# A change to a kernel

A Trainium2 kernel in raw Bass. Each change is traced through the code before it is run; then its result is given, and at the end why.

## The inputs

From the reference program:

~~~python
kernel_name = 'mk_gnn_resnorm_d2_gnn_r8_e5a633'
~~~

The reference program's inputs, by name, type and shape:

~~~text
x: float32 [6250, 256]
src: int32 [100000]
dst: int32 [100000]
L0_gnn_weight: float32 [512, 256]
L0_gnn_bias: float32 [256]
L1_gnn_W_gc: float32 [256, 256]
L1_gnn_b_gc: float32 [256]
L1_gnn_W_res: float32 [256, 256]
L1_gnn_b_res: float32 [256]
L1_gnn_Wg: float32 [256, 64]
L1_gnn_bg: float32 [64]
L1_gnn_w1: float32 [64, 256, 512]
L1_gnn_b1: float32 [64, 512]
L1_gnn_w2: float32 [64, 512, 256]
L1_gnn_b2: float32 [64, 256]
L1_gnn_gamma: float32 [256]
L1_gnn_beta: float32 [256]
~~~

## The kernel

This version passes the check below. Parts that the changes do not touch are left out, as marked.

~~~python
from contextlib import ExitStack
import concourse.bass as bass
from concourse import mybir
F32 = mybir.dt.float32
BF16 = mybir.dt.bfloat16
I32 = mybir.dt.int32
I16 = mybir.dt.int16
U8 = mybir.dt.uint8
F16 = mybir.dt.float16
U32 = mybir.dt.uint32
ALU = mybir.AluOpType
ACT = mybir.ActivationFunctionType
AX = mybir.AxisListType.X
P = 128
QUAD = 4
ROW = QUAD * P
WIN = 128
GROUP = 8
WINS = GROUP // QUAD
# ... lines 20 to 28 left out
SEVEN = 7
# ... lines 30 to 34 left out
def ds(start, size):
    return slice(start, start + size) if isinstance(start, int) else bass.ds(start, size)
def wait_count(eng, sem, count):
    if not isinstance(count, int) or count > 0:
        eng.wait_ge(sem, count)
def dense_plan():
    first, tile = [], 0
# ... lines 42 to 44 left out
    groups, used = [], [0, 0, 0]
# ... lines 46 to 61 left out
def in_pairs(eng, tiles, body):
    body(0, [0, 1])
    with eng.Fori(1, tiles // 2) as j:
        body(j, [2 * j, 2 * j + 1])
    if tiles % 2:
        body(tiles // 2, [tiles - 1])
def in_sevens(eng, tiles, body):
    n = tiles // SEVEN
    body(0, list(range(SEVEN)))
    with eng.Fori(1, n - 1) as j:
        body(j, [SEVEN * j + b for b in range(SEVEN)])
    body(n - 1, [SEVEN * (n - 1) + b for b in range(SEVEN)])
def gnn_kernel(nc, x, src, dst, w0, bias0, w_gc, b_gc, w_res, b_res, w_gate, b_gate,
               w1, b1, w2, b2, gamma, beta, out):
    N, D = x.shape
    EDGES = src.shape[0]
    NE, _, H = w1.shape
    DC = D // P
    HC = H // P
    NT = -(-N // P)
    LAST = N - (NT - 1) * P
    NWIN = -(-EDGES // (2 * GROUP * P)) * 2 * WINS
    ET = QUAD * NWIN
    IT = ET // (2 * GROUP)
    assert IT == NT and NT % 2 == 1 and NT % SEVEN == 0 and D == 2 * P and NE <= P
    TD, groups = dense_plan()
# ... lines 88 to 120 left out
        for st in range(ST + 1):
# ... lines 122 to 132 left out
    NG7 = NT // SEVEN
    CH = -(-NWIN // P)
    LASTROWS = NWIN - (CH - 1) * P
# ... lines 136 to 142 stand in the diff
    h_d = nc.dram_tensor("h_scratch", (NT * P, D), F32).ap()
# ... lines 144 to 150 stand in the diff
        def sem(name):
            return ctx.enter_context(nc.semaphore(name))
        acc = sb("acc", [P, DC, ACCW], F32)
        X = sb("X", [P, NT, D], F32)
        Y = sb("Y", [P, NT, D], F32)
# ... lines 156 to 163 left out
        gath = sb("gath", [P, 2, GROUP, D], F32)
# ... lines 165 to 173 left out
        iota_lo = sb("iota_lo", [P, P], BF16)
        iota_hi = sb("iota_hi", [P, NT], BF16)
# ... lines 176 to 190 stand in the diff
        HISTB = [banks[2][:, NT * k:NT * (k + 1)] for k in range(2)]
# ... lines 192 to 204 left out
        rows = yflat[0:1, 4 * cols + 8 * ET:]
# ... lines 206 to 210 left out
        gflat = gath[:, :, :, :].rearrange("p a k d -> p (a k d)")
        aflat = acc[:, :, :].rearrange("p c n -> p (c n)")
        at = [0]
        def carve(flat, n, pattern=None, dt=F32, **dims):
            a = flat[:, at[0]:at[0] + n]
            at[0] += n
            if dt is not F32:
                a = a.bitcast(dt)
            return a.rearrange(pattern, **dims) if pattern else a
# ... lines 220 to 229 left out
        at[0] = 4 * D + 2 * D
        G = SEVEN
        logit = carve(gflat, G * NE, "p (t e) -> p t e", t=G)
        top8 = carve(gflat, 8 * G, "p (t e) -> p t e", t=G)
# ... lines 234 to 236 left out
        before = carve(gflat, NE // 2, dt=BF16)
        both_sum = carve(gflat, NE)
        rank = carve(gflat, 2 * G)
# ... lines 240 to 246 stand in the diff
            .rearrange("p (t k e) -> p t k e", t=G, k=2)
        iota_e = carve(gflat, NE)
# ... lines 249 to 256 left out
        at[0] = 0
        w1_s = carve(aflat, 2 * DC * H, "p (b c h) -> p b c h", b=2, c=DC)
        w2_s = carve(aflat, 2 * HC * D, "p (b c d) -> p b c d", b=2, c=HC)
        b2_s = carve(aflat, 2 * D, "p (b d) -> p b d", b=2)
        xg_s = carve(aflat, 2 * D, "p (b d) -> p b d", b=2)
        xgT = carve(aflat, 2 * D, "p (b c n) -> p b c n", b=2, c=DC)
        hT = carve(aflat, 2 * H, "p (b c n) -> p b c n", b=2, c=HC)
# ... lines 264 to 281 stand in the diff
        at[0] = GROUP * D
        iota_far = carve(gflat, FARW)
# ... lines 284 to 290 left out
        const_set = sem("const_set")
# ... lines 292 to 307 left out
        dense_done = sem("dense_done")
        ys_stored = sem("ys_stored")
        y_back = sem("y_back")
        x_biased = sem("x_biased")
        table_fill = sem("table_fill")
        spacer = sem("spacer")
        pairs_done = sem("pairs_done")
        onehot_ready = sem("onehot_ready")
        hist_ready = sem("hist_ready")
# ... lines 317 to 319 left out
        x_in = [sem(f"x_in{k}") for k in range(SEVEN)]
        x_turned = sem("x_turned")
        xT_ready = sem("xT_ready")
        prep_mm = sem("prep_mm")
        prep_done = sem("prep_done")
        xs_ready = sem("xs_ready")
        bias1_ready = sem("bias1_ready")
        bias1_in = sem("bias1_in")
        hist_read = sem("hist_read")
        sqrt_done = sem("sqrt_done")
        norms_done = sem("norms_done")
        norms_ready = sem("norms_ready")
        sums_final = sem("sums_final")
# ... lines 333 to 336 left out
        far_mm = [sem(f"far_mm{k}") for k in range(2)]
# ... lines 338 to 344 stand in the diff
        sums_used = sem("sums_used")
# ... lines 346 to 351 left out
        rsqrt_asked = sem("rsqrt_asked")
        x2_ready = sem("x2_ready")
        x2_kept = sem("x2_kept")
        x2_stored = sem("x2_stored")
# ... lines 356 to 360 left out
        slots_ready = sem("slots_ready")
        route_step = sem("route_step")
# ... lines 363 to 367 left out
        bid_full = [sem(f"bid_full{b}") for b in range(2)]
        w1_full = [sem(f"w1_full{b}") for b in range(2)]
        w2_full = [sem(f"w2_full{b}") for b in range(2)]
        gid_step = sem("gid_step")
# ... lines 372 to 377 left out
        gelu_done = sem("gelu_done")
        mm2_done = sem("mm2_done")
        yo_ready = sem("yo_ready")
# ... lines 381 to 388 stand in the diff
        sq_ready = sem("sq_ready")
        var_mm = sem("var_mm")
        last_in = sem("last_in")
# ... lines 392 to 399 left out
        def spaced_wait(eng, s, count):
            if isinstance(count, int):
                wait_count(eng, s, count)
            else:
                eng.wait_ge(s, count)
                eng.sem_inc(spacer, 1)
        def parts(tiles):
            if isinstance(tiles[-1], int) and tiles[-1] == NT - 1:
                return [(0, 2, P, 0), (2, 2, P, 1), (4, 2, P, 2), (6, 1, LAST, 3)]
            return [(0, 2, P, 0), (2, 2, P, 1), (4, 3, P, 2)]
        def tile_rows(d, first, n, rows):
            return d[ds(first, n * rows), :].rearrange("(t p) d -> p t d", p=rows)
        def bcast(vec, n=P):
            return vec.rearrange("(a n) -> a n", a=1).to_broadcast([n, vec.shape[0]])
        def load_w2(eng, e, b, cond=None):
            eng.dma_start(w2_s[:, b, :, :], w2[ds(e, 1), :, :].rearrange(
                "a (c p) d -> p (a c) d", p=P), cond=cond).then_inc(w2_full[b], 16)
            eng.dma_start(b2_s[:, b, :], b2[ds(e, 1), :].to_broadcast([P, D]), cond=cond
                         ).then_inc(w2_full[b], 16)
# ... lines 419 to 423 left out
        def _(sp):
# ... lines 425 to 430 left out
            for vec, t, loaded in ((src, srcI, src_in), (dst, dstI, dst_in)):
                tv = t.rearrange("p (c e) -> p c e", c=CH)
                sp.dma_start(tv[0:n_full, CH - 1, :], vec[(CH - 1) * P * ROW:FULL * ROW]
                             .rearrange("(p e) -> p e", e=ROW)).then_inc(loaded, 16)
# ... lines 435 to 441 stand in the diff
            w0v = w0.rearrange("(c p) n -> p c n", p=P)
            load_x(0, SEVEN)
            sp.dma_start(w0_s[:, 0:DC, :], w0v[:, 0:DC, :]).then_inc(weights_in, 16)
            sp.dma_start(bias_s[:, :], bcast(bias0)).then_inc(weights_in, 16)
            sp.dma_start(wg_s[:, :, :], w_gate.rearrange("(c p) n -> p c n", p=P)).then_inc(weights_in, 16)
            sp.dma_start(bg_s[:, :], bcast(b_gate)).then_inc(weights_in, 16)
# ... lines 448 to 450 left out
            sp.dma_start(X[0:LAST, NT - 1, :], x[P * (NT - 1):N, :]).then_inc(x_in[SEVEN - 1], 16)
# ... lines 452 to 465 left out
            sp.dma_start(bias2_s[:, :], bcast(b_res)).then_inc(bias1_in, 16)
            sp.wait_ge(x_biased, NT)
            sp.dma_start(bias_s[:, :], bcast(b_gc)).then_inc(bias1_in, 16)
            sp.wait_ge(sums_mm, NT)
            sp.dma_start(w0_s[:, 0:DC, :], w_res.rearrange("(c p) n -> p c n", p=P)).then_inc(weights1_in, 16)
            def store_h(_, tiles):
                for first, n, _, k in parts(tiles):
                    sp.wait_ge(h_ready, tiles[first] + n)
# ... lines 474 to 479 left out
            load_back(1)
# ... lines 481 to 496 stand in the diff
                sp.dma_start(b1r_s[0:HC, b, :], b1[ds(e, 1), :].rearrange(
# ... lines 498 to 500 left out
            for b in range(2):
# ... lines 502 to 512 stand in the diff
            load_w1(e, 0, fresh)
# ... lines 514 to 520 stand in the diff
                    load_w1(e, 1 - b, fresh)
            for b in range(2):
                spaced_wait(sp, yo_stored[b], 16 * pairs)
                spaced_wait(sp, bid_full[b], 16 * (pairs + 2))
                spaced_wait(sp, w1_full[b], 32 * (pairs + 2 - b))
                spaced_wait(sp, w2_full[b], 32 * (pairs + 1))
# ... lines 527 to 536 stand in the diff
                    sp.wait_ge(out_ready, tiles[first] + n)
                    sp.dma_start(tile_rows(out, P * tiles[first], n, rows), X[0:rows, ds(tiles[first], n), :]
                                 ).then_inc(out_stored[k], 16)
            in_sevens(sp, NT, store_out)
            for k in range(4):
                sp.wait_ge(out_stored[k], 16 * (NG7 if k < 3 else 1))
        @block.gpsimd
        def _(pool):
            pool.memset(X[:, NT - 1, :], 1.0).then_inc(pads_set, 1)
# ... lines 546 to 548 left out
            pool.memset(ident[:, :], 0.0).then_inc(const_set, 1)
            pool.memset(ones_f[:, :], 1.0).then_inc(const_set, 1)
            pool.iota(iota_w[:, :], pattern=[[1, WIN]], base=0, channel_multiplier=0,
                      allow_small_or_imprecise_dtypes=True).then_inc(const_set, 1)
            pool.iota(iota_lo[:, :], pattern=[[1, P]], base=0, channel_multiplier=0,
                      allow_small_or_imprecise_dtypes=True).then_inc(const_set, 1)
            pool.iota(iota_code[:, :], pattern=[[1, CODES]], base=0, channel_multiplier=0,
                      allow_small_or_imprecise_dtypes=True).then_inc(const_set, 1)
            pool.iota(iota_hi[:, :], pattern=[[1, NT]], base=0, channel_multiplier=0,
                      allow_small_or_imprecise_dtypes=True).then_inc(const_set, 1)
            pool.wait_ge(const_set, 1)
# ... lines 560 to 568 stand in the diff
                    half, k = t // GROUP % 2, t % GROUP
# ... lines 570 to 573 left out
                    pool.indirect_dma_start(
                        out=gath[:, half, k, :], out_offset=None, in_=table,
                        in_offset=bass.IndirectOffsetOnAxis(ap=idx_t[:, TD + t:TD + t + 1], axis=0),
                    ).then_inc(gath_full[half * GROUP + k], 16)
            def far_gathers(L, table):
                pool.wait_ge(acc_step, acc_final[L])
                beyond = pool.value_load(flag_s[0:1, 0:1], min_val=0, max_val=ET * P)
                with pool.If(beyond > 0):
                    pool.iota(iota_far, pattern=[[1, FARW]], base=0, channel_multiplier=0,
                              allow_small_or_imprecise_dtypes=True).then_inc(far_const, 1)
# ... lines 584 to 610 left out
            pool.iota(iota_b, pattern=[[1, BL]], base=0, channel_multiplier=0,
                      allow_small_or_imprecise_dtypes=True).then_inc(route_const, 1)
# ... lines 613 to 618 left out
            pool.affine_select(out=upper, in_=upper, compare_op=ALU.is_gt, fill=0.0, base=0,
                               pattern=[[1, P]], channel_multiplier=-1).then_inc(route_const, 1)
            pool.affine_select(out=upto, in_=upto, compare_op=ALU.is_ge, fill=0.0, base=0,
                               pattern=[[1, NE]], channel_multiplier=-1).then_inc(route_const, 1)
            def store_slots(_, groups):
                for b, g in enumerate(groups):
                    spaced_wait(pool, slots_ready, g + 1)
                    for t in range(G):
# ... lines 627 to 642 stand in the diff
# ... lines 643 to 646 left out
            def blocks(j):
                for b in range(2):
                    blk = 2 * j + b
# ... lines 650 to 665 stand in the diff
            def scale_y(_, tiles):
# ... lines 667 to 671 left out
        def _(act):
# ... lines 673 to 686 left out
            def keep_panels(st):
                n = first_panel[st]
                code = QUAD * first_unit[st]
                for w, _, unit_parts in units_at[st]:
                    for slot, _, tiles, _, last in unit_parts:
                        code += tiles
                        if last:
# ... lines 694 to 699 left out
# ... lines 700 to 710 stand in the diff
                    if st + 1 < NT:
                        if (st + 1) % SEVEN == 0:
                            act.wait_ge(x_in[(st + 1) // SEVEN], 32 if st + 1 == NT - SEVEN else 16)
# ... lines 714 to 719 left out
            act.activation(rdeg[:, RS_OUT, :], rdeg[:, TMP, :], ACT.Sqrt).then_inc(sqrt_done, 1)
            act.wait_ge(sums_final, 1)
            def stage_first(i):
                spaced_wait(act, sums_mm, i - 1)
# ... lines 724 to 755 left out
            def stage_sums(tiles):
                for b, i in enumerate(tiles):
                    spaced_wait(act, sums_mm, NT + i - 1)
                    act.activation(sums_s[:, b, :, :], acc[:, :, ds(P * i, P)], ACT.Copy
                                   ).then_inc(sums_staged[b], 1)
            def keep_x2(tiles):
                for b, i in enumerate(tiles):
                    act.wait_ge(x2_turned, i + 1)
                    act.activation(x2T[:, b, :, :], banks[2 + b][:, 0:D].rearrange("p (c n) -> p c n", c=DC),
                                   ACT.Copy).then_inc(x2T_ready, 1)
                for b, i in enumerate(tiles):
                    spaced_wait(act, x2_ready, i + 1)
                    act.activation(Y[:, ds(i, 1), :].rearrange("p a d -> p (a d)"), x2_s[:, b, :], ACT.Copy
# ... lines 769 to 785 stand in the diff
# ... lines 786 to 792 left out
            def hidden(j):
                for b in range(2):
# ... lines 795 to 797 left out
                    spaced_wait(act, yo_ready, blk + 1)
# ... lines 799 to 802 left out
            def square_y(_, tiles):
                for b, i in enumerate(tiles):
                    spaced_wait(act, var_mm, i + 1 - SEVEN)
                    spaced_wait(act, centred, i + 1)
# ... lines 807 to 815 stand in the diff
            pe.wait_ge(const_set, 7)
            for n, (t, made) in enumerate(((srcF, 1), (srcF, 1), (dstF, 2), (dstF, 2))):
# ... lines 818 to 904 left out
            def step(L, st):
                e = hist_first[st] if L == 0 else HU + first_unit[st]
                if L == 0:
                    pe.wait_ge(hist_ready, e + 1)
                    degrees(e)
                    e += 1
                n = TD * L + QUAD * first_unit[st]
                p = NPAN * L + first_panel[st]
                lo, hi = slices_at[st][1:]
                chunks = 1 + sum(len(unit[2]) for unit in units_at[st])
                k = 1
                dense(L, st, lo, lo + (hi - lo) // chunks)
                for _, _, unit_parts in units_at[st]:
                    pe.wait_ge(hist_ready, e + 1)
                    for part in unit_parts:
                        build(L, n, p, e, part)
                        p += part[4]
                        dense(L, st, lo + (hi - lo) * k // chunks, lo + (hi - lo) * (k + 1) // chunks)
                        k += 1
                    if L == 0:
                        degrees(e)
                    n += QUAD
                    e += 1
                if st < NT:
                    turn_x(L, st)
                if L == 0:
                    pe.wait_ge(hist_ready, e + 1)
                    degrees(e)
                sums(L, st)
                if st < NT:
                    prep(L, st)
# ... lines 936 to 950 left out
                def body(pair, tiles):
                    for b, i in enumerate(tiles):
                        pe.wait_ge(sums_staged[b], L * ((NT + 1 - b) // 2) + pair + 1)
                        wait_count(pe, x2_ready if L else sums_used, i - 1)
                        for c in range(DC):
                            last = pe.matmul(banks[b][:, 0:D], sums_s[:, b, c, :], w[:, c0 + c, :],
                                             start=(c == 0), stop=(c == DC - 1))
                        last.then_inc(sums_mm, 1)
# ... lines 959 to 1040 left out
            def product2(blk, n_before, b):
                wait_count(pe, yo_ready, blk - 1)
                pe.wait_ge(w2_full[b], 32 * (n_before + 1))
# ... lines 1044 to 1057 left out
                    product2(blk, j, b)
# ... lines 1059 to 1076 stand in the diff
            def link(ins):
                steps[0] += 1
                ins.then_inc(dve_step, 1)
                dve.wait_ge(dve_step, steps[0])
# ... lines 1081 to 1085 left out
            dve.sem_inc(tabs_made, 1)
            dve.wait_ge(dst_in, 3 * 16)
            link(v.tensor_copy(dstF, dstI))
            dve.sem_inc(tabs_made, 1)
            link(v.tensor_reduce(wmin, dstF.rearrange("p (c e) -> p c e", c=2 * CH), AX, ALU.min))
            link(v.tensor_scalar(wmin, wmin, float(N - 1), None, ALU.min))
            dve.sem_inc(tabs_made, 1)
# ... lines 1093 to 1137 left out
            dve.sem_inc(tabs_made, 1)
# ... lines 1139 to 1144 left out
            link(v.tensor_copy(lohi_t[:, 2, :], dstN.bitcast(I32)))
            dve.wait_ge(flag_summed, 1)
            link(v.tensor_copy(flag_s[:, :], banks[1][0:1, 0:1]))
            dve.sem_inc(win_set, 1)
            dve.wait_ge(weights_in, 4 * 16)
            dve.wait_ge(const_set, 8)
            def one_hots(L, st):
                g = ST * L + st
                if g >= 2:
                    dve.wait_ge(pairs_done, GROUP // 2 * (g - 1))
                v.tensor_tensor(onehot[:, st % 2, :, :],
                                iota_w[:, :].unsqueeze(1).to_broadcast([P, GROUP, WIN]),
                                rel_t[:, GROUP * st:GROUP * (st + 1)].unsqueeze(2)
                                .to_broadcast([P, GROUP, WIN]), ALU.is_equal).then_inc(onehot_ready, 1)
# ... lines 1159 to 1307 left out
            def row_norm(roots):
                me, ve, mo, vo = (stats[:, :, k] for k in (1, 2, 4, 5))
                v.tensor_tensor(row_t[:, SUM, :], me, mo, ALU.add)
                v.tensor_tensor(row_t[:, VAR, :], ve, vo, ALU.add)
                link(v.tensor_tensor(row_t[:, DIFF, :], me, mo, ALU.subtract))
                link(v.tensor_tensor(row_t[:, DIFF, :], row_t[:, DIFF, :], row_t[:, DIFF, :], ALU.mult))
                link(v.scalar_tensor_tensor(row_t[:, VAR, :], row_t[:, DIFF, :], D / 4.0, row_t[:, VAR, :],
                                            ALU.mult, ALU.add))
                link(v.tensor_scalar(row_t[:, VAR, :], row_t[:, VAR, :], 1.0 / D, LN_EPS, ALU.mult, ALU.add))
                dve.sem_inc(rsqrt_asked, 1)
                dve.wait_ge(sqrt_done, roots)
                link(v.reciprocal(row_t[:, RSTD, :], row_t[:, RSTD, :]))
                link(v.scalar_tensor_tensor(row_t[:, NMR, :], row_t[:, SUM, :], -0.5, row_t[:, RSTD, :],
                                            ALU.mult, ALU.mult))
# ... lines 1322 to 1334 left out
            def step1(st):
                u = first_unit[st]
                code = TD + QUAD * u
                for k, (w, t, unit_parts) in enumerate(units_at[st]):
                    src_one_hots(u + k, t)
                    code_one_hots(1, u + k, t)
                    if k == 0:
# ... lines 1342 to 1346 left out
                        else:
                            for j in range(4):
                                dve.wait_ge(h_stored[j], 16 * (NG7 if j < 3 else 1))
# ... lines 1350 to 1362 left out
            add_windows(1, ST - 1)
# ... lines 1364 to 1370 stand in the diff
                    wait_count(dve, x2_turned, i - 1)
# ... lines 1372 to 1375 left out
            def step(g, n, ins, spaced=False):
                ins.then_inc(route_step, 1)
                (spaced_wait if spaced else wait_count)(dve, route_step, STEPS * g + n)
            def choose(g, half):
                dve.wait_ge(logit_mm, G * (g + 1))
                step(g, 1, v.tensor_tensor(
                    logit, banks[4 + half][:, 0:G * NE].rearrange("p (t e) -> p t e", t=G),
                    bg_s[:, :].unsqueeze(1).to_broadcast([P, G, NE]), ALU.add), spaced=True)
# ... lines 1384 to 1389 stand in the diff
            def mark(g):
                step(g, 4, v.tensor_copy(top2f.rearrange("p (t k) -> p t k", k=2), top8i[:, :, 0:2]))
# ... lines 1392 to 1398 stand in the diff
                    step(g, 7, v.tensor_tensor(both[0:LAST, G - 1, :], pick[0:LAST, G - 1, 0, :],
                                               pick[0:LAST, G - 1, 1, :], ALU.add))
                else:
                    dve.sem_inc(route_step, 1)
                    step(g, 7, v.tensor_tensor(both, pick[:, :, 0, :], pick[:, :, 1, :], ALU.add))
                dve.sem_inc(both_ready, 1)
            def place(s, g, half):
# ... lines 1406 to 1411 left out
                v.tensor_reduce(both_sum, both.rearrange("p t e -> p e t"), AX, ALU.add)
                v.scalar_tensor_tensor(slotf, top2f, float(CAP), rank, ALU.mult, ALU.add)
# ... lines 1414 to 1422 stand in the diff
                for q in range(0, n, 2):
# ... lines 1424 to 1437 left out
                if len(groups) == 1:
                    choose(2 * s, 0)
                    mark(2 * s)
# ... lines 1441 to 1448 stand in the diff
            link(v.tensor_scalar(cnt[0:NE, 1:2].bitcast(I32), cnt[0:NE, 1:2].bitcast(I32), 7, None,
                                 ALU.arith_shift_right))
            link(v.tensor_copy(cnt[0:NE, 2:3], cnt[0:NE, 1:2].bitcast(I32)))
            dve.sem_inc(blk_step, 1)
# ... lines 1453 to 1455 left out
            dve.sem_inc(blk_step, 1)
# ... lines 1457 to 1470 left out
            link(v.tensor_tensor(blk_new[:, 2:BL], blk_row[0:1, 1, 2:BL], blk_row[0:1, 0, 2:BL], ALU.mult))
            link(v.tensor_scalar(cnt[0:1, 4:5], banks[2][0:1, 0:1], 3.0, 1.0, ALU.max, ALU.add))
# ... lines 1473 to 1492 stand in the diff
                v.tensor_copy(xgT[:, b, :, :], banks[b][:, 0:D].rearrange("p (c n) -> p c n", c=DC)
                              ).then_inc(xgT_ready, 1)
            def copy_b1(blk, b):
                dve.wait_ge(b1_turned, blk + 1)
                wait_count(dve, gelu_done, HC * (blk - 1) if not isinstance(blk, int) or blk > 1 else 0)
                v.tensor_copy(b1T[:, b, :], banks[b][:, D:D + HC]).then_inc(b1T_ready, 1)
            def blocks(j):
                for b in range(2):
                    blk = 2 * j + b
# ... lines 1502 to 1512 stand in the diff
            copy_xT(1, 1)
            row_ids(2, 1, 0)
            copy_b1(0, 0)
# ... lines 1516 to 1534 stand in the diff
                for b, i in enumerate(tiles):
                    v.tensor_tensor(Y[:, ds(i, 1), :], Y[:, ds(i, 1), :], mean_s.unsqueeze(1), ALU.subtract
                                    ).then_inc(centred, 1)
            in_sevens(dve, NT, centre)
# ... lines 1539 to 1545 stand in the diff
            dve.sem_inc(scale_ready, 1)
            def final_sum(group, tiles):
# ... lines 1548 to 1551 left out
                for b, i in enumerate(tiles):
                    dve.wait_ge(beta_added, i + 1)
                    if b < BY_POOL:
                        dve.wait_ge(scaled, BY_POOL * group + b + 1)
                    else:
                        dve.wait_ge(own_scaled, own * group + b - BY_POOL + 1)
                    v.tensor_tensor(X[:, ds(i, 1), :], X[:, ds(i, 1), :], Y[:, ds(i, 1), :], ALU.add
                                    ).then_inc(summed, 1)
                for b, i in enumerate(tiles):
                    spaced_wait(dve, summed, i + 1)
                    v.bn_stats(stats[:, ds(i, 1), :].rearrange("p a s -> p (a s)"),
# ... lines 1563 to 1569 stand in the diff
# ... lines 1570 to 1595 left out
~~~

## The check

Each version is built for the chip and then run in the instruction-level simulator with its race detector on. The run must end, and the outputs must be finite and agree with the reference within bounds. A version can fail by a data race, a semaphore race, a deadlock, NaN or inf, wrong values, a read of memory that it has not written, or a refusal by the build. The simulator fills memory that was never written with NaN and refuses most reads of bytes that still belong to an earlier tile. The race detector takes semaphore waits and drains, with what follows from them, as order. Queue order serves between TensorE's matmuls and transposes, except in the row-tile case below; on another engine it does not order a compute instruction's write after an earlier compute instruction's read, whatever the distance. It also counts as data races, when nothing orders them, two engines on one PSUM bank and 32-partition quadrant, reads included; two matmuls from different row tiles of one tiling mode into one bank and quadrant; and two Pool instructions in which different Q7 cores both read or both write the same 16 partitions, the cores being counted from each operand's start partition. A wait on an engine's compute instruction covers its earlier compute instructions. Most reads of SBUF or PSUM bytes last written under another tensor's name are refused, padding included.

## Change 1, to the kernel above

~~~diff
--- before.py
+++ after.py
@@ -136,7 +136,7 @@
     ACCW = NT * P + WIN - 16
     assert ACCW >= N + WIN and ACCW >= NT * P
     ASSIGN = 2 * N
-    YROWS = 2 * NT * P
+    YROWS = (NT + 1) * P
     SLOTS = NE * CAP
     MAXBLK = NE + ASSIGN // P
     BL = -(-(MAXBLK + 8) // 8) * 8
@@ -144,7 +144,7 @@
     x2_d = nc.dram_tensor("x2_scratch", (NT * P, D), F32).ap()
     y_d = nc.dram_tensor("y_scratch", (YROWS, D), F32).ap()
     y01_d = nc.dram_tensor("y01_scratch", (NT * P, D), F32).ap()
-    slot_d = nc.dram_tensor("slot_scratch", (SLOTS + P, 1), I32).ap()
+    slot_d = nc.dram_tensor("slot_scratch", (SLOTS + P, 2), I32).ap()
     with ExitStack() as ctx:
         def sb(name, shape, dt):
             return ctx.enter_context(nc.sbuf_tensor(name, shape, dt))
@@ -176,15 +176,15 @@
         bias_s = sb("bias_s", [P, D], F32)
         bias2_s = sb("bias2_s", [P, D], F32)
         ys = bias2_s
-        zero_s = sb("zero_s", [P, D], F32)
+        beta_s = sb("beta_s", [P, D], F32)
         bg_s = sb("bg_s", [P, NE], F32)
         rdeg = sb("rdeg", [P, 6, NT], F32)
         DEG_IN, DEG_OUT, R_IN, RS_IN, RS_OUT, TMP = range(6)
         flag_s = sb("flag_s", [1, 1], I32)
         small = sb("small", [P, 8], F32)
         ones_f = sb("ones_f", [P, P], F32)
-        ids_t = sb("ids_t", [P, NT, 2], I32)
-        vals_t = sb("vals_t", [P, NT, 2], F32)
+        ids_t = sb("ids_t", [P, NT], I32)
+        pad_row = sb("pad_row", [P, 1], F32)
         blk_n = sb("blk_n", [1, 1], I32)
         banks = [ctx.enter_context(nc.psum_tensor(f"bank{i}", [P, 512], F32)) for i in range(8)]
         WINB = banks[0:2]
@@ -240,7 +240,11 @@
         slotf = carve(gflat, 2 * G)
         overf = carve(gflat, 2 * G)
         slot_s = carve(gflat, 4 * G, "p (b t k) -> p b t k", b=2, t=G, dt=I32)
-        ids_s = carve(gflat, 4 * G, "p (b t k) -> p b t k", b=2, t=G, dt=I32)
+        entry_f = carve(gflat, 8 * G, "p (b t k e) -> p b t k e", b=2, t=G, k=2)
+        entry_s = gflat[:, at[0] - 8 * G:at[0]].bitcast(I32).rearrange("p (b t k e) -> p b t k e", b=2, t=G, k=2)
+        gap = carve(gflat, 2 * G, "p (b t) -> p b t", b=2)
+        odds = carve(gflat, 2 * G, "p (b t) -> p b t", b=2)
+        den = carve(gflat, G)
         pick = oh_lo[:, :, :, :, :].rearrange("p a s t n -> p (a s t n)").bitcast(F32)[:, 0:2 * G * NE] \
             .rearrange("p (t k e) -> p t k e", t=G, k=2)
         prod = onehot[:, :, :, :].rearrange("p a k w -> p (a k w)")[:, 0:2 * G * NE] \
@@ -264,18 +268,17 @@
         yo_s = carve(aflat, 2 * D, "p (b d) -> p b d", b=2)
         b1r_s = carve(aflat, 2 * P, "p (b n) -> p b n", b=2)
         b1T = carve(aflat, 2 * HC, "p (b c) -> p b c", b=2)
-        bids_all = carve(aflat, BL, dt=I32)
+        gates_all = carve(aflat, 2 * BL, "p (n e) -> p n e", e=2)
+        bids_all = aflat[:, at[0] - 2 * BL:at[0]].bitcast(I32).rearrange("p (n e) -> p n e", e=2)
         bids_s = carve(aflat, 2, dt=I32)
         gid_s = carve(aflat, 2, dt=I32)
-        tmp_s = carve(aflat, 4)
-        ya_s = carve(aflat, SEVEN * D, "p (b d) -> p b d", b=SEVEN)
-        yb_s = carve(aflat, SEVEN * D, "p (b d) -> p b d", b=SEVEN)
-        sq_s = ya_s
+        b2g_s = carve(aflat, 2 * D, "p (b d) -> p b d", b=2)
+        sq_s = carve(aflat, SEVEN * D, "p (b d) -> p b d", b=SEVEN)
         mean_s = carve(aflat, D)
         scale_s = carve(aflat, D)
         bn_s = carve(aflat, 2 * D, "p (b d) -> p b d", b=2)
         assert at[0] <= DC * ACCW
-        fill = gath[:, 1, :, :].rearrange("p k d -> p (k d)")[:, 0:(SLOTS + P) // P].bitcast(I32)
+        fill = gath[:, 1, :, :].rearrange("p k d -> p (k d)")[:, 0:2 * (SLOTS + P) // P].bitcast(I32)
         FARW = 448
         NFAR = NT * P // FARW
         assert NFAR * FARW == NT * P and FARW <= 512 and FARW <= GROUP * WIN
@@ -338,7 +341,10 @@
         far_step = [sem(f"far_step{k}") for k in range(2)]
         fill_set = sem("fill_set")
         slots_cleared = sem("slots_cleared")
-        y_cleared = sem("y_cleared")
+        y_begun = sem("y_begun")
+        gap_ready = sem("gap_ready")
+        odds_ready = sem("odds_ready")
+        b2g_ready = sem("b2g_ready")
         deg_ready = sem("deg_ready")
         sums_staged = [sem(f"sums_staged{b}") for b in range(2)]
         sums_mm = sem("sums_mm")
@@ -381,8 +387,6 @@
         yo_stored = [sem(f"yo_stored{b}") for b in range(2)]
         experts_done = sem("experts_done")
         y_full = [sem(f"y_full{k}") for k in range(4)]
-        ya_added = sem("ya_added")
-        yb_added = sem("yb_added")
         mean_mm = sem("mean_mm")
         mean_ready = sem("mean_ready")
         centred = sem("centred")
@@ -435,7 +439,7 @@
                 sp.dma_start(tv[n_full:n_full + 1, CH - 1, 0:REST],
                              vec[FULL * ROW:EDGES].rearrange("(p e) -> p e", p=1)
                              ).then_inc(loaded, 16)
-            sp.wait_ge(fill_set, 2)
+            sp.wait_ge(fill_set, 1)
             sp.dma_start(slot_d.rearrange("(p s) a -> p (s a)", p=P), fill).then_inc(slots_cleared, 16)
             def load_x(k, n):
                 sp.dma_start(X[:, SEVEN * k:SEVEN * k + n, :], tile_rows(x, P * SEVEN * k, n, P)).then_inc(x_in[k], 16)
@@ -481,16 +485,19 @@
             def store_x2(_, tiles):
                 for b, i in enumerate(tiles):
                     sp.wait_ge(x2_kept, i + 1)
-                    sp.dma_start(x2_d[ds(P * i, P), :], Y[:, ds(i, 1), :].rearrange("p a d -> p (a d)")
-                                 ).then_inc(x2_stored, 16)
+                    for d, stored in ((x2_d, x2_stored), (y_d, y_begun)):
+                        sp.dma_start(d[ds(P * i, P), :], Y[:, ds(i, 1), :].rearrange("p a d -> p (a d)")
+                                     ).then_inc(stored, 16)
             in_pairs(sp, NT, store_x2)
+            sp.dma_start(y_d[NT * P:YROWS, :], Y[:, 0, :]).then_inc(y_begun, 16)
             sp.wait_ge(blocks_ready, 1)
             pairs = sp.value_load(blk_n[0:1, 0:1], min_val=2, max_val=(BL - 8) // 2)
             for b in range(2):
                 sp.wait_ge(slots_stored[b], 32 * G * ((NG7 + 1 - b) // 2))
             def load_ids(blk, b):
                 first = sp.value_load(blk_s[0:1, ds(blk, 1)], min_val=0, max_val=SLOTS)
-                sp.dma_start(bids_all[:, ds(blk, 1)], slot_d[ds(first, P), :]).then_inc(bid_full[b], 16)
+                sp.dma_start(bids_all[:, ds(blk, 1), :].rearrange("p a e -> p (a e)"), slot_d[ds(first, P), :]
+                             ).then_inc(bid_full[b], 16)
             def load_w1(e, b, cond=None):
                 sp.dma_start(w1_s[:, b, :, :], w1[ds(e, 1), :, :].rearrange(
                     "a (c p) h -> p (a c) h", p=P), cond=cond).then_inc(w1_full[b], 16)
@@ -502,11 +509,10 @@
                 e = sp.value_load(blk_e[0:1, b:b + 1], min_val=0, max_val=NE - 1)
                 load_w1(e, b)
                 load_w2(sp, e, b)
-            sp.wait_ge(y_cleared, 16 * NT)
             sp.dma_start(bias2_s[:, :], bcast(gamma)).then_inc(last_in, 16)
-            sp.dma_start(zero_s[:, :], bcast(beta)).then_inc(last_in, 16)
+            sp.dma_start(beta_s[:, :], bcast(beta)).then_inc(last_in, 16)
             for blk in (2, 3):
-                sp.wait_ge(gid_step, 3 * (blk - 1))
+                sp.wait_ge(gid_step, blk - 1)
                 load_ids(blk, blk % 2)
             e, fresh = weights_of(sp, 2)
             sp.wait_ge(mm1_done, HC)
@@ -514,7 +520,7 @@
             with sp.Fori(0, pairs) as j:
                 for b in range(2):
                     blk = 2 * j + b
-                    spaced_wait(sp, gid_step, 3 * (blk + 3))
+                    spaced_wait(sp, gid_step, blk + 3)
                     load_ids(blk + 4, b)
                     e, fresh = weights_of(sp, blk + 3)
                     spaced_wait(sp, mm1_done, HC * (blk + 2))
@@ -527,10 +533,7 @@
             def load_y(_, tiles):
                 for first, n, rows, k in parts(tiles):
                     i = tiles[first]
-                    wait_count(sp, yb_added, i + n - SEVEN)
-                    for y_s, row in ((ya_s, P * i), (yb_s, N + P * i)):
-                        sp.dma_start(y_s[0:rows, first:first + n, :], tile_rows(y_d, row, n, rows)
-                                     ).then_inc(y_full[k], 16)
+                    sp.dma_start(Y[0:rows, ds(i, n), :], tile_rows(y_d, P * i, n, rows)).then_inc(y_full[k], 16)
             in_sevens(sp, NT, load_y)
             def store_out(_, tiles):
                 for first, n, rows, k in parts(tiles):
@@ -560,9 +563,9 @@
             pool.affine_select(out=ident[:, :], in_=ident[:, :], compare_op=ALU.not_equal, fill=1.0,
                                base=0, pattern=[[-1, P]], channel_multiplier=1).then_inc(const_set, 1)
             pool.memset(fill, ASSIGN).then_inc(fill_set, 1)
-            pool.memset(zero_s[:, :], 0.0).then_inc(fill_set, 1)
-            pool.iota(ids_t[:, :, :], pattern=[[P, NT], [N, 2]], base=0, channel_multiplier=1
-                      ).then_inc(const_set, 1)
+            pool.iota(ids_t[:, :], pattern=[[P, NT]], base=0, channel_multiplier=1).then_inc(const_set, 1)
+            pool.iota(pad_row[:, :], pattern=[[0, 1]], base=NT * P, channel_multiplier=1,
+                      allow_small_or_imprecise_dtypes=True).then_inc(const_set, 1)
             pool.wait_ge(slots_cleared, 16)
             def layer(L, table):
                 for t in range(ET - TD):
@@ -627,16 +630,16 @@
                         rows = LAST if isinstance(g, int) and G * g + t == NT - 1 else P
                         for k in range(2):
                             pool.indirect_dma_start(
-                                out=slot_d, in_=ids_s[0:rows, b, t, k:k + 1], in_offset=None,
+                                out=slot_d, in_=entry_s[0:rows, b, t, k, :], in_offset=None,
                                 out_offset=bass.IndirectOffsetOnAxis(ap=slot_s[0:rows, b, t, k:k + 1], axis=0),
                                 bounds_check=SLOTS - 1, oob_is_err=False).then_inc(slots_stored[b], 16)
             in_pairs(pool, NG7, store_slots)
             pool.wait_ge(blocks_ready, 1)
             pool.wait_ge(x2_stored, 16 * NT)
             pairs = pool.value_load(blk_n[0:1, 0:1], min_val=2, max_val=(BL - 8) // 2)
-            pool.wait_ge(y_cleared, 16 * NT)
+            pool.wait_ge(y_begun, 16 * (NT + 1))
             def gather_rows(blk, b):
-                spaced_wait(pool, gid_step, 3 * (blk + 1))
+                spaced_wait(pool, gid_step, blk + 1)
                 pool.indirect_dma_start(
                     out=xg_s[:, b, :], out_offset=None, in_=x2_d,
                     in_offset=bass.IndirectOffsetOnAxis(ap=gid_s[:, b:b + 1], axis=0)).then_inc(xg_full[b], 16)
@@ -650,16 +653,18 @@
                     spaced_wait(pool, xg_turned, blk + 2)
                     gather_rows(blk + 3, 1 - b)
                     spaced_wait(pool, yo_ready, blk + 1)
+                    spaced_wait(pool, yo_stored[1 - b], 16 * (j + b))
                     pool.indirect_dma_start(
                         out=y_d, in_=yo_s[:, b, :], in_offset=None,
                         out_offset=bass.IndirectOffsetOnAxis(ap=bids_s[:, b:b + 1], axis=0),
-                        bounds_check=ASSIGN - 1, oob_is_err=False).then_inc(yo_stored[b], 16)
-            with pool.Fori(0, pairs) as j:
+                        compute_op=ALU.add).then_inc(yo_stored[b], 16)
+            blocks(0)
+            with pool.Fori(1, pairs) as j:
                 blocks(j)
             pool.wait_ge(last_in, 32)
             def add_beta(_, tiles):
                 for b, i in enumerate(tiles):
-                    pool.tensor_tensor(X[:, ds(i, 1), :], X[:, ds(i, 1), :], zero_s[:, :].unsqueeze(1), ALU.add
+                    pool.tensor_tensor(X[:, ds(i, 1), :], X[:, ds(i, 1), :], beta_s[:, :].unsqueeze(1), ALU.add
                                        ).then_inc(beta_added, 1)
             in_pairs(pool, NT, add_beta)
             pool.wait_ge(scale_ready, 1)
@@ -700,11 +705,7 @@
                             n += 1
             act.wait_ge(x_in[0], 16)
             copy_xs(0, 0)
-            act.wait_ge(fill_set, 2)
             for st in range(ST):
-                if st < NT:
-                    act.dma_start(y_d[2 * P * st:2 * P * (st + 1), :].rearrange("(p r) d -> p r d", p=P),
-                                  zero_s[:, :].unsqueeze(1).to_broadcast([P, 2, D])).then_inc(y_cleared, 16)
                 keep_panels(st)
                 if st < NT:
                     turned_x(0, st)
@@ -769,17 +770,24 @@
                                    ).then_inc(x2_kept, 1)
                 ahead = [i + 4 for i in tiles]
                 stage_sums([i for i in ahead if not isinstance(i, int) or i < NT])
+            def odds_of(g, half):
+                spaced_wait(act, gap_ready, g + 1)
+                spaced_wait(act, slots_ready, g - 1)
+                act.activation(odds[:, half, :], gap[:, half, :], ACT.Exp).then_inc(odds_ready, 1)
+            def keep_route(s, groups):
+                n = G * len(groups)
+                for q in range(0, n, 2):
+                    if q == 4 and not (isinstance(s, int) and s == 0):
+                        odds_of(2 * s - 1, 1)
+                    if q == G + 5:
+                        odds_of(2 * s, 0)
+                    keep_x2([2 * G * s + t for t in (q, q + 1) if t < n])
+                if len(groups) == 1:
+                    odds_of(2 * s, 0)
             act.wait_ge(sums_final, 2)
             stage_sums([0, 1])
             stage_sums([2, 3])
-            keep_x2([0, 1])
-            with act.Fori(1, NT // 2 - 2) as j:
-                keep_x2([2 * j, 2 * j + 1])
-            for j in (NT // 2 - 2, NT // 2 - 1):
-                keep_x2([2 * j, 2 * j + 1])
-            keep_x2([NT - 1])
-            act.wait_ge(rsqrt_asked, 2)
-            act.activation(vals_t[:, :, 1:2], vals_t[:, :, 1:2], ACT.Exp).then_inc(sqrt_done, 1)
+            in_pairs(act, NG7, keep_route)
             act.wait_ge(blocks_ready, 1)
             pairs = act.value_load(blk_n[0:1, 0:1], min_val=2, max_val=(BL - 8) // 2)
             def gelus(blk, b):
@@ -807,9 +815,9 @@
                     act.activation(sq_s[:, b, :], Y[:, ds(i, 1), :].rearrange("p a d -> p (a d)"), ACT.Square
                                    ).then_inc(sq_ready, 1)
             in_sevens(act, NT, square_y)
+            act.wait_ge(rsqrt_asked, 2)
+            act.activation(bn_s[:, 1, :], bn_s[:, 0, :], ACT.Sqrt).then_inc(sqrt_done, 1)
             act.wait_ge(rsqrt_asked, 3)
-            act.activation(bn_s[:, 1, :], bn_s[:, 0, :], ACT.Sqrt).then_inc(sqrt_done, 1)
-            act.wait_ge(rsqrt_asked, 4)
             act.activation(row_t[:, RSTD, :], row_t[:, VAR, :], ACT.Sqrt).then_inc(sqrt_done, 1)
         @block.tensor
         def _(pe):
@@ -1059,18 +1067,22 @@
             experts(0)
             with pe.Fori(1, pairs) as j:
                 experts(j)
-            def col_sums(bank, data, ready, done):
-                def body(_, tiles):
-                    for b, i in enumerate(tiles):
-                        rows = LAST if isinstance(i, int) and i == NT - 1 else P
-                        pe.wait_ge(ready, i + 1)
-                        pe.matmul(bank[:, 0:D], ones_f[0:rows, :], data(b, i)[0:rows, :],
-                                  start=isinstance(i, int) and i == 0, stop=isinstance(i, int) and i == NT - 1
-                                  ).then_inc(done, 1)
-                return body
-            in_sevens(pe, NT, col_sums(banks[0], lambda b, i: Y[:, ds(i, 1), :].rearrange("p a d -> p (a d)"),
-                                       yb_added, mean_mm))
-            in_sevens(pe, NT, col_sums(banks[1], lambda b, i: sq_s[:, b, :], sq_ready, var_mm))
+            def col_sum(bank, data, i, done):
+                rows = LAST if isinstance(i, int) and i == NT - 1 else P
+                pe.matmul(bank[:, 0:D], ones_f[0:rows, :], data[0:rows, :],
+                          start=isinstance(i, int) and i == 0, stop=isinstance(i, int) and i == NT - 1
+                          ).then_inc(done, 1)
+            def sums_y(group, tiles):
+                for first, n, _, k in parts(tiles):
+                    pe.wait_ge(y_full[k], 16 * (group + 1 if k < 3 else 1))
+                    for i in tiles[first:first + n]:
+                        col_sum(banks[0], Y[:, ds(i, 1), :].rearrange("p a d -> p (a d)"), i, mean_mm)
+            in_sevens(pe, NT, sums_y)
+            def sums_sq(_, tiles):
+                for b, i in enumerate(tiles):
+                    pe.wait_ge(sq_ready, i + 1)
+                    col_sum(banks[1], sq_s[:, b, :], i, var_mm)
+            in_sevens(pe, NT, sums_sq)
         @block.vector
         def _(dve):
             steps = [0]
@@ -1364,7 +1376,7 @@
             far_windows(1)
             dve.wait_ge(route_const, 9)
             dve.wait_ge(y_back, 32 * SEVEN)
-            STEPS = 13
+            STEPS = 15
             def make_x2(tiles):
                 for b, i in enumerate(tiles):
                     dve.wait_ge(sums_mm, NT + i + 1)
@@ -1384,6 +1396,7 @@
                 for t in range(G):
                     last = v.max(top8[:, t, :], logit[:, t, :])
                 step(g, 2, last, spaced=True)
+                v.tensor_tensor(gap[:, half, :], top8[:, :, 1], top8[:, :, 0], ALU.subtract).then_inc(gap_ready, 1)
                 for t in range(G):
                     last = v.max_index(top8i[:, t, :], top8[:, t, :], logit[:, t, :])
                 step(g, 3, last)
@@ -1392,7 +1405,6 @@
                 step(g, 5, v.tensor_tensor(pick.rearrange("p t k e -> p (t k) e"),
                                            iota_e.unsqueeze(1).to_broadcast([P, 2 * G, NE]),
                                            top2f.unsqueeze(2).to_broadcast([P, 2 * G, NE]), ALU.is_equal))
-                v.tensor_copy(vals_t[:, ds(G * g, G), :], top8[:, :, 0:2])
                 if isinstance(g, int) and g == NG7 - 1:
                     v.tensor_tensor(both[:, 0:G - 1, :], pick[:, 0:G - 1, 0, :], pick[:, 0:G - 1, 1, :], ALU.add)
                     step(g, 6, v.memset(both[:, G - 1, :], 0.0))
@@ -1414,9 +1426,15 @@
                 step(g, 10, v.tensor_scalar(overf, rank, float(CAP), float(OVER), ALU.is_ge, ALU.mult))
                 step(g, 11, v.tensor_tensor(before, before, both_sum, ALU.add))
                 spaced_wait(dve, slots_stored[half], 32 * G * s)
-                v.tensor_copy(ids_s[:, half, :, :], ids_t[:, ds(G * g, G), :]).then_inc(route_step, 1)
-                step(g, 13, v.tensor_tensor(slot_s[:, half, :, :].rearrange("p t k -> p (t k)"), slotf, overf,
-                                            ALU.add))
+                for k in range(2):
+                    last = v.tensor_copy(entry_s[:, half, :, k, 0], ids_t[:, ds(G * g, G)])
+                last.then_inc(route_step, 1)
+                v.tensor_tensor(slot_s[:, half, :, :].rearrange("p t k -> p (t k)"), slotf, overf, ALU.add)
+                spaced_wait(dve, odds_ready, g + 1)
+                step(g, 13, v.tensor_scalar(den, odds[:, half, :], 1.0, None, ALU.add))
+                step(g, 14, v.reciprocal(entry_f[:, half, :, 0, 1], den))
+                step(g, 15, v.tensor_tensor(entry_f[:, half, :, 1, 1], odds[:, half, :], entry_f[:, half, :, 0, 1],
+                                            ALU.mult))
                 dve.sem_inc(slots_ready, 1)
             def route(s, groups):
                 n = G * len(groups)
@@ -1441,8 +1459,6 @@
                     place(s, 2 * s, 0)
             in_pairs(dve, NG7, route)
             dve.sem_inc(blk_step, 1)
-            link(v.tensor_tensor(vals_t[:, :, 1:2], vals_t[:, :, 1:2], vals_t[:, :, 0:1], ALU.subtract))
-            dve.sem_inc(rsqrt_asked, 1)
             dve.wait_ge(blk_mm, 1)
             link(v.tensor_scalar(cnt[0:NE, 0:1], banks[4][0:NE, 0:1], float(CAP), float(P - 1), ALU.min, ALU.add))
             link(v.tensor_copy(cnt[0:NE, 1:2].bitcast(I32), cnt[0:NE, 0:1]))
@@ -1473,20 +1489,12 @@
             link(v.tensor_copy(cnt[0:1, 5:6].bitcast(I32), cnt[0:1, 4:5]))
             link(v.tensor_scalar(blk_n[:, :], cnt[0:1, 5:6].bitcast(I32), 1, None, ALU.arith_shift_right))
             dve.sem_inc(blocks_ready, 1)
-            dve.wait_ge(sqrt_done, 3)
-            link(v.tensor_scalar(vals_t[:, :, 0:1], vals_t[:, :, 1:2], 1.0, None, ALU.add))
-            link(v.reciprocal(vals_t[:, :, 0:1], vals_t[:, :, 0:1]))
-            link(v.tensor_tensor(vals_t[:, :, 1:2], vals_t[:, :, 1:2], vals_t[:, :, 0:1], ALU.mult))
             pairs = dve.value_load(blk_n[0:1, 0:1], min_val=2, max_val=(BL - 8) // 2)
             def row_ids(blk, n_before, b):
                 dve.wait_ge(bid_full[b], 16 * (n_before + 1))
                 spaced_wait(dve, xg_turned, blk - 1)
-                v.tensor_scalar(tmp_s[:, 0:1], bids_all[:, ds(blk, 1)], float(N), float(-N), ALU.is_ge, ALU.mult
-                                ).then_inc(gid_step, 1)
-                spaced_wait(dve, gid_step, 3 * blk + 1)
-                v.tensor_tensor(tmp_s[:, 1:2], bids_all[:, ds(blk, 1)], tmp_s[:, 0:1], ALU.add).then_inc(gid_step, 1)
-                dve.wait_ge(gid_step, 3 * blk + 2)
-                v.tensor_scalar(gid_s[:, b:b + 1], tmp_s[:, 1:2], float(N - 1), None, ALU.min).then_inc(gid_step, 1)
+                v.tensor_scalar(gid_s[:, b:b + 1], bids_all[:, ds(blk, 1), 0:1].rearrange("p a e -> p (a e)"),
+                                float(N - 1), None, ALU.min).then_inc(gid_step, 1)
             def copy_xT(blk, b):
                 dve.wait_ge(xg_turned, blk + 1)
                 wait_count(dve, mm1_done, HC * (blk - 1) if not isinstance(blk, int) or blk > 1 else 0)
@@ -1502,11 +1510,16 @@
                     row_ids(blk + 3, j + 1 + b, 1 - b)
                     copy_b1(blk + 1, 1 - b)
                     copy_xT(blk + 2, b)
+                    spaced_wait(dve, w2_full[b], 32 * (j + 1))
+                    gate = gates_all[:, ds(blk, 1), 1:2].rearrange("p a e -> p (a e)")
+                    v.tensor_scalar(b2g_s[:, b, :], b2_s[:, b, :], gate, None, ALU.mult).then_inc(b2g_ready, 1)
                     spaced_wait(dve, yo_stored[b], 16 * j)
-                    v.tensor_copy(bids_s[:, b:b + 1], bids_all[:, ds(blk, 1)])
+                    v.tensor_scalar(bids_s[:, b:b + 1], bids_all[:, ds(blk, 1), 0:1].rearrange("p a e -> p (a e)"),
+                                    pad_row[:, 0:1], None, ALU.min)
+                    spaced_wait(dve, b2g_ready, blk + 1)
                     dve.wait_ge(mm2_done, blk + 1)
-                    v.tensor_tensor(yo_s[:, b, :], banks[6 + b][:, 0:D], b2_s[:, b, :], ALU.add
-                                    ).then_inc(yo_ready, 1)
+                    v.scalar_tensor_tensor(yo_s[:, b, :], banks[6 + b][:, 0:D], gate, b2g_s[:, b, :],
+                                           ALU.mult, ALU.add).then_inc(yo_ready, 1)
             row_ids(0, 0, 0)
             row_ids(1, 0, 1)
             copy_xT(0, 0)
@@ -1516,19 +1529,6 @@
             blocks(0)
             with dve.Fori(1, pairs) as j:
                 blocks(j)
-            def add_experts(group, tiles):
-                for first, n, _, k in parts(tiles):
-                    dve.wait_ge(y_full[k], 32 * (group + 1 if k < 3 else 1))
-                    for which, y_s, before_it, done in ((0, ya_s, None, ya_added), (1, yb_s, ya_added, yb_added)):
-                        for b in range(first, first + n):
-                            i = tiles[b]
-                            yi = Y[:, ds(i, 1), :].rearrange("p a d -> p (a d)")
-                            if before_it:
-                                dve.wait_ge(before_it, i + 1)
-                            v.scalar_tensor_tensor(yi, y_s[:, b, :],
-                                                   vals_t[:, ds(i, 1), which:which + 1].rearrange("p a b -> p (a b)"),
-                                                   yi, ALU.mult, ALU.add).then_inc(done, 1)
-            in_sevens(dve, NT, add_experts)
             dve.wait_ge(mean_mm, NT)
             link(v.tensor_scalar(mean_s, banks[0][:, 0:D], 1.0 / N, None, ALU.mult))
             def centre(_, tiles):
@@ -1539,7 +1539,7 @@
             dve.wait_ge(var_mm, NT)
             link(v.tensor_scalar(bn_s[:, 0, :], banks[1][:, 0:D], 1.0 / N, BN_EPS, ALU.mult, ALU.add))
             dve.sem_inc(rsqrt_asked, 1)
-            dve.wait_ge(sqrt_done, 4)
+            dve.wait_ge(sqrt_done, 3)
             link(v.reciprocal(bn_s[:, 1, :], bn_s[:, 1, :]))
             dve.wait_ge(last_in, 32)
             link(v.tensor_tensor(scale_s, bn_s[:, 1, :], bias2_s[:, :], ALU.mult))
@@ -1563,7 +1563,7 @@
                                X[:, ds(i, 1), :].rearrange("p a d -> p (a d)")).then_inc(stats2, 1)
             in_sevens(dve, NT, final_sum)
             dve.wait_ge(stats2, NT)
-            row_norm(5)
+            row_norm(4)
             def norm_out(p, tiles):
                 for b, i in enumerate(tiles):
                     xi = X[:, ds(i, 1), :].rearrange("p a d -> p (a d)")
~~~

### Trace

1. Hunks in order.
 - Shapes: `YROWS` becomes `(NT + 1) * P`; `slot_d` gains a second column.
 - SBUF: `zero_s` becomes `beta_s`; `ids_t` becomes [P, NT]; `vals_t` goes; `pad_row` is new.
 - `gflat` carve: `ids_s` out; `entry_f`/`entry_s`, `gap`, `odds`, `den` in.
 - `aflat` carve: `bids_all`/`gates_all` are pairs, `tmp_s`, `ya_s`, `yb_s` go, `b2g_s` comes, `sq_s` stands alone; `fill` doubles.
 - Semaphores: `y_cleared`, `ya_added`, `yb_added` out; `y_begun`, `gap_ready`, `odds_ready`, `b2g_ready` in.
 - SP: `fill_set` 1; x2 also stored to `y_d`; `gid_step` counts one per block; `load_y` loads straight into `Y`.
 - Pool: iotas, scatter of pairs, scatter-add to `y_d` with waits on `yo_stored[1 - b]`.
 - ACT: zero stores gone, `odds_of`/`keep_route`, sqrt renumbering.
 - PE: `sums_y` waits on `y_full`. DVE: gap, gates in `place`, gated output, `add_experts` removed, sqrt counts.

2. Carves. `entry_f` takes 8*7 = 56 floats and its split is 2*7*2*2 = 56. The `gflat` change is 56+14+14+7-28 = 63 floats out of 4096 (D = 256); the carve after it is partly left out. `aflat` loses 14*D + 4 + BL and gains 2*BL + 2*D + 7*D, so it shrinks unless BL exceeds 5*D; `assert at[0] <= DC * ACCW` guards it. `fill` is 2*(SLOTS+P)/P columns, equal to the row split of `slot_d`.

3. Constants. Does `pad_row` reach DVE in order? It is the ninth `const_set` increment while DVE waits for 8, but DVE later does `dve.wait_ge(route_const, 9)` on later Pool instructions, and a wait covers an engine's earlier ones. Closed.

4. Padding. Unwritten slots hold the integer 2N in both words. `min(2N, NT*P + p)` gives a distinct row per partition, within YROWS. The gate word read as float is a tiny denormal, so a pad row adds about nothing. A token picks two different experts, so within one expert's block the indices do not repeat; `CAP` is defined in left-out lines.

5. Scatter-add order. Block 2j waits `yo_stored[1]` >= 16*j, so block 2j-1 has landed. Block 2j+1 waits `yo_stored[0]` >= 16*(j+1), so block 2j has landed. Trip 0: block 0 has no wait, block 1 waits 16. Trip 1: block 2 waits 16 on `yo_stored[1]`. Each accumulate is alone in flight, as the Trainium skill's DMA page demands for accumulating DMAs. The base values are awaited by `pool.wait_ge(y_begun, 16 * (NT + 1))`, matching NT stores plus the tail store. Closed.

6. Route. `gap` is written after step 2's wait on `top8`; step 3's wait covers its read before `top8` is rewritten. `odds` reuse waits `slots_ready` >= g-1. In `place`, the id copies make increment 12, then 13, 14, 15 with waits: STEPS = 15 agrees. `entry` rewriting waits `slots_stored[half]`, and Pool reads only after `slots_ready`. Could ACT and DVE block each other? ACT asks for group 2s-1 after keeping tiles 14s to 14s+3 and for group 2s after 14s+11; the matching positions of `choose` and `place` in `route` are left out, so no deadlock can be shown.

7. Block loop. `row_ids` makes one increment per block, and every consumer was divided by three: `gather_rows` waits blk+1, `load_ids(blk + 4)` waits blk+3. For `b2g_s[b]`, is block 2j's write ordered after block 2j-2's read? `copy_xT(2j + 2)` precedes it and waits `xg_turned` 2j+3. That turn needs the gather of 2j+2, which Pool issues after its wait for `yo_ready` 2j-1. Closed. `b2g_ready` orders the read; only the bank operand is in PSUM among the tensor inputs of `scalar_tensor_tensor`.

8. Sqrt counts: 1 for degrees, 2 for the first row norm if its left-out call asks for it, 3 for batch norm, 4 for `row_norm(4)`. ACT waits `rsqrt_asked` 2 then 3. These agree.

9. The final load. SP waits for all `yo_stored`, then runs
 `sp.dma_start(Y[0:rows, ds(i, n), :], tile_rows(y_d, P * i, n, rows)).then_inc(y_full[k], 16)`.
 The deleted line was `wait_count(sp, yb_added, i + n - SEVEN)`. With it, group 1 part 0 (i = 7, n = 2) waited `yb_added` >= 2, so group 0 part 0 had landed and been consumed before the same `y_full[0]` was used again. Does anything replace that wait?

10. By hand: group 0 issues tiles 0-1 on `y_full[0]`, 2-3 on `y_full[1]`, 4-6 on `y_full[2]`. Group 1 then issues tiles 7-8 on `y_full[0]` at once, with no wait between. A middle group does the same; the last adds `y_full[3]`. All groups' loads can be in flight, NG7 of them sharing each of the first three semaphores.

11. The consumer: `pe.wait_ge(y_full[k], 16 * (group + 1 if k < 3 else 1))`. For group 0, k = 0, the wait is for 16 while up to 16*NG7 increments may arrive from separate DMAs. Does the one SP queue order them? The Trainium skill's DMA page states that completion is not first-in first-out per issuing engine, and that two in-flight DMAs on one semaphore let a partial-count wait pass early. For example, 10 increments from tiles 0-1 plus 6 from tiles 7-8 make 16, and the matmul would then read parts of `Y` not yet landed. Distinct destinations in `Y` remove the buffer conflict but not this.

12. Does an outside order close it? The last group's wait is for the total of its semaphore and is sound, but it comes after the earlier groups' matmuls. The printed `h_stored` and `x2_stored` waits are for full totals too, so they raise no such question. `sums_y` has no other wait. The finding stands for every group but the last; NG7 is odd, and the first and last trips with `Fori(1, n - 1)` imply several groups.

13. Remaining: `centre` writes `Y` after `mean_mm` NT, and `banks[0]` is rewritten only after `yo_stored`, hence after DVE's last use of it. `gamma` and `beta_s` are awaited through `last_in` 32.

14. Weighing: the accumulate chain, gates and counts hold in what is printed. The partial-count waits on `y_full[0..2]`, met by increments of several unordered DMAs, do not depend on data. A semaphore race is the expected first report, with the matching unordered read of `Y` as its consequence.

Verdict before the run: it fails with a semaphore race (chance of passing: 7 in 100).

### Result

The version failed with a semaphore race.

~~~text
SemaphoreRace: PE (I-18379) waits for semaphore $234 y_full0 >= 16, which can be met by SP (I-806) (incremented it to 16) and also by SP (I-828) (incremented it to 32): on hardware the wait may pass after either.
~~~

## Trying a fix

Step 11 found this: PE's `y_full0 >= 16` belongs to group 0, SP's I-806 counts to 16 and group 1's I-828 to 32. `load_y` must hold each later part until PE has passed the previous group's wait; `mean_mm` shows that.

~~~diff
--- before.py
+++ after.py
@@ -534,4 +534,5 @@
                 for first, n, rows, k in parts(tiles):
                     i = tiles[first]
+                    wait_count(sp, mean_mm, i + n - SEVEN)
                     sp.dma_start(Y[0:rows, ds(i, n), :], tile_rows(y_d, P * i, n, rows)).then_inc(y_full[k], 16)
             in_sevens(sp, NT, load_y)
~~~

Group 1's part 0 now waits for two `mean_mm` increments, which follow PE's wait for 16. Parts 1 and 2 wait for 4 and 7, and the shorter last parts also follow the matching waits. Group 0 has nonpositive counts, so it starts freely, and PE consumes parts in load order, so no cycle arises. The remaining risk is a second fault in the partly hidden `choose`, `place` and `odds_of` interleaving. Chance of passing: 82 in 100.

The patched version passed the check.

The run confirms that `wait_count(sp, mean_mm, i + n - SEVEN)` removes the race and brings no deadlock; the patched version was not run on a chip. It cures the fault: a later group's increments come after the PE wait that must not count them. It gives up loading `Y` further ahead than the matching parts of the next group. The run also passed the interleaving of `choose`, `place` and `odds_of` that the forecast left open.

## Why change 1 failed

A wait for part of a semaphore's total is safe as the proof that DMAs have landed only if each increment it does not count is ordered after the wait, or after the increments it counts. One issuing queue gives neither: by the Trainium skill's DMA page, completion is not first-in first-out per issuing engine. Before the change, DVE's progress through `yb_added` gave that order. A chip could read stale `Y`; not run.

The trace in hindsight. The forecast was right. Step 9 found the deleted wait, step 11 traced its loss to the wait that the message names, and step 12 ruled out another order. The result settles that the check does not take one SP queue as order for these loads. Step 6 left the meeting of ACT and DVE open because `route` is partly left out, and step 8 rested on a left-out call; the patched version ran to its end with right values, so neither hid a fault that the check finds. The same run found no race on `pad_row`, which agrees with step 3.

To carry over. When a change removes a consumer whose progress throttled DMA loads, check whether that wait also kept only one group's loads in flight on each semaphore; if it did, partial-count waits need a new throttle or separate semaphores.
